# Edge stage: source indices kept resident in SBUF and handed to the gathers by GpSimd copies, with the index semaphores and the GpSimd loop rewritten

A Trainium2 kernel in raw Bass, reviewed for correctness before it was run.

## The reference

~~~python
import numpy as np
import jax
import jax.numpy as jnp
def _softmax(x, axis=-1):
    return jax.nn.softmax(x, axis=axis)
def _gelu(x):
    return jax.nn.gelu(x, approximate=True)
def _silu(x):
    return jax.nn.silu(x)
def _sigmoid(x):
    return jax.nn.sigmoid(x)
def _layernorm(x, axis=-1, eps=1e-05):
    m = jnp.mean(x, axis=axis, keepdims=True)
    v = jnp.var(x, axis=axis, keepdims=True)
    return (x - m) / jnp.sqrt(v + eps)
def _scatter_add(tgt, idx, src, axis=0):
    return tgt.at[idx].add(src)
def _segment_sum(src, seg, n):
    return jax.ops.segment_sum(src, seg, n)
kernel_name = 'mk_gnn_resnorm_d2_gnn_r8_eefc10'
def setup_inputs(seed: int=0):
    np.random.seed(seed)
    _w = jnp.asarray
    def _rec_inputs():
        import jax
        import jax.numpy as jnp
        _gk = jax.random.key(seed)
        x = -0.0003713 + 1 * jax.random.normal(jax.random.fold_in(_gk, 1), (6250, 256), jnp.float32)
        src = jax.random.randint(jax.random.fold_in(_gk, 2), (200000,), 0, 6250, jnp.int32)
        dst = jnp.minimum((6250 * jax.random.uniform(jax.random.fold_in(_gk, 3), (200000,)) ** 2.0).astype(jnp.int32), 49999)
        _o = jnp.argsort(dst, stable=True)
        src = src[_o]
        dst = dst[_o]
        edge_attr_64 = 0.000151818 + 1.00006 * jax.random.normal(jax.random.fold_in(_gk, 11), (200000, 64), jnp.float32)
        edge_weight = jax.random.uniform(jax.random.fold_in(_gk, 13), (200000,), jnp.float32, 0.0, 4.99999)
        return (x, src, dst, edge_attr_64, edge_weight)
    x, src, dst, edge_attr_64, edge_weight = _rec_inputs()
    def _L0_gnn_setup():
        import jax, jax.numpy as jnp
        import numpy as np
        N, IN_CH, HEADS, OUT_CH, E = (6250, 256, 4, 64, 100000)
        key = jax.random.key(seed)
        k1, k2, k3, k4, k5 = jax.random.split(key, 5)
        x = jax.random.normal(k1, (N, IN_CH), dtype=jnp.float32)
        edge_index = jax.random.randint(k2, (2, E), 0, N, dtype=jnp.int64)
        bw = float(np.sqrt(6.0 / (IN_CH + HEADS * OUT_CH)))
        ba = float(np.sqrt(6.0 / (HEADS + OUT_CH)))
        weight = jax.random.uniform(k3, (IN_CH, HEADS * OUT_CH), jnp.float32, -bw, bw)
        attn_l = jax.random.uniform(k4, (HEADS, OUT_CH), jnp.float32, -ba, ba)
        attn_r = jax.random.uniform(k5, (HEADS, OUT_CH), jnp.float32, -ba, ba)
        return {'x': x, 'edge_index': edge_index, 'weight': weight, 'attn_l': attn_l, 'attn_r': attn_r}
    _L0_gnn_all = _L0_gnn_setup()
    _L0_gnn_in = {k: v for k, v in _L0_gnn_all.items() if k in ('weight', 'attn_l', 'attn_r')}
    del _L0_gnn_all
    def _L1_gnn_setup():
        import jax, jax.numpy as jnp
        import numpy as np
        H = 256
        R = 64
        N = 2500
        E = 40000
        CUTOFF_LO = 0.0
        CUTOFF_UP = 5.0
        LN_EPS = 1e-05
        def _layernorm(x, g, b):
            mu = jnp.mean(x, axis=-1, keepdims=True)
            var = jnp.var(x, axis=-1, keepdims=True)
            return (x - mu) * jax.lax.rsqrt(var + LN_EPS) * g + b
        def _cosine_cutoff(r):
            c = 0.5 * (jnp.cos(r * (jnp.pi / CUTOFF_UP)) + 1.0)
            return c * (r < CUTOFF_UP).astype(r.dtype)
        key = jax.random.key(seed)
        ks = jax.random.split(key, 16)
        def xavier(k, shape):
            fan_in, fan_out = (shape[1], shape[0])
            lim = np.sqrt(6.0 / (fan_in + fan_out))
            return jax.random.uniform(k, shape, jnp.float32, -lim, lim)
        x = jax.random.normal(ks[0], (N, H), jnp.float32)
        edge_index = jax.random.randint(ks[1], (2, E), 0, N, jnp.int64)
        edge_weight = jax.random.uniform(ks[2], (E,), jnp.float32, 0.0, CUTOFF_UP)
        edge_attr = jax.random.normal(ks[3], (E, R), jnp.float32)
        return {'x': x, 'edge_index': edge_index, 'edge_weight': edge_weight, 'edge_attr': edge_attr, 'ln_g': jnp.ones((H,), jnp.float32), 'ln_b': jnp.zeros((H,), jnp.float32), 'Wq': xavier(ks[4], (H, H)), 'bq': jnp.zeros((H,), jnp.float32), 'Wk': xavier(ks[5], (H, H)), 'bk': jnp.zeros((H,), jnp.float32), 'Wv': xavier(ks[6], (H, H)), 'bv': jnp.zeros((H,), jnp.float32), 'Wo': xavier(ks[7], (H, H)), 'bo': jnp.zeros((H,), jnp.float32), 'Wdk': xavier(ks[8], (H, R)), 'bdk': jnp.zeros((H,), jnp.float32), 'Wdv': xavier(ks[9], (H, R)), 'bdv': jnp.zeros((H,), jnp.float32)}
    _L1_gnn_all = _L1_gnn_setup()
    _L1_gnn_in = {k: v for k, v in _L1_gnn_all.items() if k in ('ln_g', 'ln_b', 'Wq', 'bq', 'Wk', 'bk', 'Wv', 'bv', 'Wo', 'bo', 'Wdk', 'bdk', 'Wdv', 'bdv')}
    del _L1_gnn_all
    return {'x': x, 'src': src, 'dst': dst, 'edge_attr_64': edge_attr_64, 'edge_weight': edge_weight, 'L0_gnn_weight': _L0_gnn_in['weight'], 'L0_gnn_attn_l': _L0_gnn_in['attn_l'], 'L0_gnn_attn_r': _L0_gnn_in['attn_r'], 'L1_gnn_ln_g': _L1_gnn_in['ln_g'], 'L1_gnn_ln_b': _L1_gnn_in['ln_b'], 'L1_gnn_Wq': _L1_gnn_in['Wq'], 'L1_gnn_bq': _L1_gnn_in['bq'], 'L1_gnn_Wk': _L1_gnn_in['Wk'], 'L1_gnn_bk': _L1_gnn_in['bk'], 'L1_gnn_Wv': _L1_gnn_in['Wv'], 'L1_gnn_bv': _L1_gnn_in['bv'], 'L1_gnn_Wo': _L1_gnn_in['Wo'], 'L1_gnn_bo': _L1_gnn_in['bo'], 'L1_gnn_Wdk': _L1_gnn_in['Wdk'], 'L1_gnn_bdk': _L1_gnn_in['bdk'], 'L1_gnn_Wdv': _L1_gnn_in['Wdv'], 'L1_gnn_bdv': _L1_gnn_in['bdv']}
def reference(x, src, dst, edge_attr_64, edge_weight, L0_gnn_weight, L0_gnn_attn_l, L0_gnn_attn_r, L1_gnn_ln_g, L1_gnn_ln_b, L1_gnn_Wq, L1_gnn_bq, L1_gnn_Wk, L1_gnn_bk, L1_gnn_Wv, L1_gnn_bv, L1_gnn_Wo, L1_gnn_bo, L1_gnn_Wdk, L1_gnn_bdk, L1_gnn_Wdv, L1_gnn_bdv):
    import jax
    import jax.numpy as jnp
    def _L0_gnn_ref(x, edge_index, weight, attn_l, attn_r):
        import jax, jax.numpy as jnp
        import numpy as np
        N, IN_CH, HEADS, OUT_CH, E = (6250, 256, 4, 64, 100000)
        heads, out_ch = attn_l.shape
        n = x.shape[0]
        xt = jnp.matmul(x, weight).reshape(-1, heads, out_ch)
        row, col = (edge_index[0], edge_index[1])
        alpha_l = jnp.einsum('ehd,hd->eh', xt[row], attn_l)
        alpha_r = jnp.einsum('ehd,hd->eh', xt[col], attn_r)
        alpha = jax.nn.softmax(jax.nn.leaky_relu(alpha_l + alpha_r, 0.01), axis=1)
        tmp = jnp.einsum('nh,nhd->nd', alpha[:n], xt[col[:n]])
        out = jnp.broadcast_to(tmp[:, None, :], (n, heads, out_ch))
        return out.reshape(n, heads * out_ch)
    def _L1_gnn_ref(x, edge_index, edge_weight, edge_attr, ln_g, ln_b, Wq, bq, Wk, bk, Wv, bv, Wo, bo, Wdk, bdk, Wdv, bdv):
        import jax, jax.numpy as jnp
        import numpy as np
        H = 256
        R = 64
        N = 2500
        E = 40000
        CUTOFF_LO = 0.0
        CUTOFF_UP = 5.0
        LN_EPS = 1e-05
        def _layernorm(x, g, b):
            mu = jnp.mean(x, axis=-1, keepdims=True)
            var = jnp.var(x, axis=-1, keepdims=True)
            return (x - mu) * jax.lax.rsqrt(var + LN_EPS) * g + b
        def _cosine_cutoff(r):
            c = 0.5 * (jnp.cos(r * (jnp.pi / CUTOFF_UP)) + 1.0)
            return c * (r < CUTOFF_UP).astype(r.dtype)
        src = edge_index[0]
        dst = edge_index[1]
        x_norm = _layernorm(x, ln_g, ln_b)
        q = x_norm @ Wq.T + bq
        k = x_norm @ Wk.T + bk
        v = x_norm @ Wv.T + bv
        dk = jax.nn.silu(edge_attr @ Wdk.T + bdk)
        dv = jax.nn.silu(edge_attr @ Wdv.T + bdv)
        q_i = q[dst]
        k_j = k[src]
        v_j = v[src]
        attn = jnp.sum(q_i * k_j * dk, axis=1)
        attn = jax.nn.silu(attn) * _cosine_cutoff(edge_weight)
        msg = v_j * dv * attn[:, None]
        agg = jax.ops.segment_sum(msg, dst, num_segments=x.shape[0])
        out = agg @ Wo.T + bo
        return x + out
    edge_index = jnp.stack([src, dst])
    x = _layernorm(x + _L0_gnn_ref(x, edge_index, L0_gnn_weight, L0_gnn_attn_l, L0_gnn_attn_r), axis=-1)
    x = _layernorm(x + _L1_gnn_ref(x, edge_index, edge_weight, edge_attr_64, L1_gnn_ln_g, L1_gnn_ln_b, L1_gnn_Wq, L1_gnn_bq, L1_gnn_Wk, L1_gnn_bk, L1_gnn_Wv, L1_gnn_bv, L1_gnn_Wo, L1_gnn_bo, L1_gnn_Wdk, L1_gnn_bdk, L1_gnn_Wdv, L1_gnn_bdv), axis=-1)
    return x
_drawn_inputs = setup_inputs
def setup_inputs(seed=0):
    import zlib
    import numpy as np
    out = dict(_drawn_inputs(seed))
    spreads = {'L1_gnn_ln_g': (1.0, 0.2),
     'L1_gnn_ln_b': (0.0, 0.1),
     'L1_gnn_bq': (0.0, 0.1),
     'L1_gnn_bk': (0.0, 0.1),
     'L1_gnn_bv': (0.0, 0.1),
     'L1_gnn_bo': (0.0, 0.396),
     'L1_gnn_bdk': (0.0, 0.1),
     'L1_gnn_bdv': (0.0, 0.1)}
    factors = {}
    for name, (base, spread) in spreads.items():
        noise = np.random.default_rng([zlib.crc32(name.encode()), seed]).standard_normal(out[name].shape)
        drawn = base * np.exp(spread * noise) if base else spread * noise
        out[name] = jnp.asarray(drawn.astype(out[name].dtype))
    for name, factor in factors.items():
        out[name] = (out[name] * factor).astype(out[name].dtype)
    return out
~~~

## The kernel before

This version passed the check below.

Parts that the change does not touch are left out, as marked.

~~~python
import math
from contextlib import ExitStack
import concourse.bass as bass
from concourse import mybir
P = 128
F32 = mybir.dt.float32
F32R = mybir.dt.float32r
BF16 = mybir.dt.bfloat16
I32 = mybir.dt.int32
U32 = mybir.dt.uint32
ALU = mybir.AluOpType
ACT = mybir.ActivationFunctionType
AX = mybir.AxisListType
EPS = 1e-5
BIASED = 20
SLOPE = 0.01
CUTOFF = 5.0
H = 256
HEADS = 4
DH = H // HEADS
R = 64
LOT = 10
GROUP = 4
SPAN = P * GROUP
BLOCK_TILES = 16
BLOCK = P * BLOCK_TILES
def gnn_kernel(nc, x, x_turned, src_tiles, dst_tiles, edge_weight_tiles, src_first, dst_first, attr_groups, n_edges,
               weight, attn_l, attn_r, ln_g, ln_b, wqkv_t, bqkv, wo_t, bo, wd_t, bd, out):
    N = x.shape[0]
    BLOCKS = src_tiles.shape[1] // BLOCK_TILES
    TILES = -(-N // P)
    NP = (TILES + 1) * P
    FULL, REST = N // P, N % P
    TAB = H + 2 * HEADS
    SPARE_TILES, SPARE_ROWS = divmod(BLOCKS * BLOCK - n_edges, P)
    assert SPARE_TILES <= BLOCKS
    xt_tab = nc.dram_tensor("xt_tab", (TILES * P, TAB), F32, kind="Internal").ap()
    left_tab = nc.dram_tensor("left_tab", (TILES * P, HEADS), F32, kind="Internal").ap()
    q_tab = nc.dram_tensor("q_tab", (NP, 2 * H), F32, kind="Internal").ap()
    kv_tab = nc.dram_tensor("kv_tab", (TILES * P, 2 * H), F32, kind="Internal").ap()
    sum_tab = nc.dram_tensor("sum_tab", (NP, H), F32, kind="Internal").ap()
    with ExitStack() as top:
        def keep(name, shape, dt):
            return top.enter_context(nc.sbuf_tensor(name, shape, dt))
# ... lines 45 to 68 left out
        with nc.cleanup_on_exit(), ExitStack() as ctx:
            def sb(name, shape, dt):
                return ctx.enter_context(nc.sbuf_tensor(name, shape, dt))
            def psum(name, shape, dt):
                return ctx.enter_context(nc.psum_tensor(name, shape, dt))
            def sem(name):
                return nc.alloc_semaphore(name=name)
# ... lines 76 to 78 left out
            SLOTS = 6
# ... lines 80 to 118 left out
            PAIRS = range(0, TILES, 2)
            LOTS = LOT // 2
            stored = [sem(f"stored{j}") for j in range(LOTS)]
            projected, projected_copied = sem("projected"), sem("projected_copied")
            with nc.Block() as block:
# ... lines 124 to 156 left out
                def _(pool):
                    nc.gpsimd.memset(ident[:], 0.0).then_inc(ident_zero, 1)
                    pool.wait_ge(ident_zero, 1)
                    nc.gpsimd.affine_select(out=ident[:], in_=ident[:], compare_op=ALU.not_equal, fill=1.0,
                                            base=0, pattern=[[-1, P]], channel_multiplier=1).then_inc(ident_ready, 1)
                    if REST:
                        nc.gpsimd.memset(x_sb[:, FULL, :], 0.0)
                        nc.gpsimd.memset(x_t[:, :, N:TILES * P], 0.0).then_inc(pad_zero, 1)
                    nc.gpsimd.memset(ident_bf[:], 0.0).then_inc(ident_zero, 1)
                    pool.wait_ge(ident_zero, 2)
                    nc.gpsimd.affine_select(out=ident_bf[:], in_=ident_bf[:], compare_op=ALU.not_equal, fill=1.0,
                                            base=0, pattern=[[-1, P]], channel_multiplier=1).then_inc(ident_ready, 1)
                    nc.gpsimd.iota(iota_i[:], pattern=[[1, P]], base=0, channel_multiplier=0).then_inc(iota_ready, 1)
                    nc.gpsimd.iota(steps_i[:], pattern=[[P, 64]], base=0, channel_multiplier=0).then_inc(iota_ready, 1)
                    pool.dma_start(wd_raw[0:R, :], wd_t).then_inc(wd_landed, 16)
                    pool.dma_start(wd_raw[R:P, :], wd_t).then_inc(wd_landed, 16)
# ... lines 173 to 180 left out
                    nc.gpsimd.partition_all_reduce(all_ends[:].rearrange("p a b -> p (a b)"), ends[:].rearrange("p a b -> p (a b)"),
                                                   P, bass.bass_isa.ReduceOp.max).then_inc(all_ready, 1)
                    pool.wait_ge(small_landed, 16 * 4)
                    nc.gpsimd.tensor_scalar(bo_half[:], bo_rep[:], half_one[:], no_shift[:], ALU.mult, ALU.add).then_inc(half_ready, 1)
                    pool.wait_ge(half_ready, 1)
                @block.scalar
# ... lines 187 to 311 left out
        edge_stage(nc, dict(
            ident_bf=ident_bf, iota=iota, steps=steps, src_tiles=src_tiles, dst_f=dst_f, cut=cut, window_f=window_f, walk=walk, total=total,
            wd_hi_lo=wd_hi_lo, wd_bias=wd_bias, q_tab=q_tab, kv_tab=kv_tab, sum_tab=sum_tab, attr_groups=attr_groups,
            high=high, low=low, q_win=q_win, hot=hot, hot_t=hot_t, weighed_hot=weighed_hot, NP=NP, N=N, BLOCKS=BLOCKS))
        output_stage(nc, dict(
            x_sb=x_sb, ident=ident, wo=wo, bo_half=bo_half, sum_tab=sum_tab, out=out, N=N))
class Scope:
    def __init__(self, nc, ctx, prefix):
        self.nc, self.ctx, self.prefix = nc, ctx, prefix
    def sb(self, name, shape, dt):
        return self.ctx.enter_context(self.nc.sbuf_tensor(self.prefix + name, shape, dt))
    def psum(self, name, shape, dt):
        return self.ctx.enter_context(self.nc.psum_tensor(self.prefix + name, shape, dt))
    def sem(self, name):
        return self.nc.alloc_semaphore(name=self.prefix + name)
    def sems(self, name, n):
        return [self.sem(f"{name}{j}") for j in range(n)]
def layer0(nc, shared):
# ... lines 330 to 332 left out
    C = 5
    HEAD = (2, 3, 3, 4)
    EARLY = len(HEAD)
    LATER, LAST = divmod(TILES - sum(HEAD), C)
    SIZES = HEAD + (C,) * LATER + ((LAST,) if LAST else ())
    CHUNKS = len(SIZES)
    STARTS = [sum(SIZES[:g]) for g in range(CHUNKS)]
    assert sum(SIZES) == TILES
    CHUNK_OF = [g for g in range(CHUNKS) for _ in range(SIZES[g])]
    RING = 2 * C
    DST_RING = 3 * C
    OUT = 6
    SLOTS = 3
    with nc.cleanup_on_exit(), ExitStack() as ctx:
        scope = Scope(nc, ctx, "l0_")
        sb, psum, sem, sems = scope.sb, scope.psum, scope.sem, scope.sems
        by_src = sb("by_src", [P, TILES, HEADS], F32)
        by_dst = sb("by_dst", [P, DST_RING, TAB], F32)
# ... lines 351 to 376 left out
        kv_ps = psum("kv_ps", [P, SLOTS, 2 * H], F32)
        src_landed, dst_landed, x_landed = sems("src_landed", CHUNKS), sems("dst_landed", CHUNKS), sems("x_landed", CHUNKS)
        scored, leaked, topped, centred, exped, totalled, inverted, alpha_ready = (
            sem(n) for n in ("scored", "leaked", "topped", "centred", "exped", "totalled", "inverted", "alpha_ready"))
# ... lines 381 to 385 left out
        turned, turned_copied, q_done, kv_done, q_high, q_low, kv_copied = (
            sem(n) for n in ("turned", "turned_copied", "q_done", "kv_done", "q_high", "q_low", "kv_copied"))
        q_stored, kv_stored = sems("q_stored", OUT), sems("kv_stored", OUT)
        ones_ready, biased = sem("ones_ready"), sem("biased")
        def chunk(g):
            return range(STARTS[g], STARTS[g] + SIZES[g]) if 0 <= g < CHUNKS else range(0)
        def rows(t):
            return slice(t * P, (t + 1) * P)
        zeroed = sem("zeroed")
        blank = [range(a, min(a + 2, TILES + 1)) for a in range(0, TILES + 1, 2)]
        def x_loads(g):
            return len({(t + 1) * P <= x.shape[0] for t in chunk(g)})
        with nc.Block() as block:
            @block.gpsimd
            def _(pool):
                for g in range(CHUNKS):
                    for t in chunk(g):
                        pool.indirect_dma_start(by_src[:, t, :], None, left_tab,
                                                bass.IndirectOffsetOnAxis(ap=first_idx[:, 0, t:t + 1], axis=0)).then_inc(src_landed[g], 16)
                    for t in chunk(g):
                        if t >= DST_RING:
                            pool.wait_ge(weighed_ready, t - DST_RING + 1)
                        pool.indirect_dma_start(by_dst[:, t % DST_RING, :], None, xt_tab,
                                                bass.IndirectOffsetOnAxis(ap=first_idx[:, 1, t:t + 1], axis=0)).then_inc(dst_landed[g], 16)
                for g in range(CHUNKS):
                    for i, t in enumerate(chunk(g)):
                        pool.wait_ge(normed_ready, t + 1)
                        nc.gpsimd.tensor_scalar(x_sb[:, t, :], x_sb[:, t, :], rstd[:, g, 0, i:i + 1], shift[:, g, 0, i:i + 1],
                                                ALU.mult, ALU.add).then_inc(x1_ready, 1)
                        if t >= TILES - BIASED // 2:
                            first = 2 * (t - TILES + BIASED // 2)
                            pool.wait_ge(x1_ready, first + 2)
                            for u in (first, first + 1):
                                nc.gpsimd.tensor_tensor(x_sb[:, u, :], x_sb[:, u, :], bo_half[:], ALU.add).then_inc(biased, 1)
                pool.wait_ge(x1_ready, TILES)
                pool.wait_ge(biased, BIASED)
# ... lines 422 to 536 left out
            def _(dve):
# ... lines 538 to 640 left out
                for g in range(CHUNKS + 1):
# ... lines 642 to 650 left out
                    if g < CHUNKS:
                        mix(g, leaving[1:3])
                        invert(g)
                        shifts(g)
                        if g < EARLY:
                            scores(g + 1)
                            centre(g + 1)
                    else:
                        queries(leaving[1:3])
                    queries(leaving[3:4])
                queries(late)
                queries(range(TILES, TILES + 3))
class Visits:
    KINDS = {"cur": (3, 1), "prev": (2, 1), "prev2": (1, 1), "now16": (16, 16), "next16": (32, 16), "now32": (32, 32), "late32": (16, 32)}
    def __init__(self, eng, name, kinds):
        self.eng, self.kinds = eng, kinds.split()
        self.cur, self.prev, self.prev2, self.now16, self.next16, self.now32, self.late32 = (
            eng.alloc_register(f"{name}_{x}") if x in self.kinds else None
            for x in ("cur", "prev", "prev2", "now16", "next16", "now32", "late32"))
        for register, kind in self.registers():
            eng.reg_mov(register, self.KINDS[kind][0])
    def registers(self):
        every = {"cur": self.cur, "prev": self.prev, "prev2": self.prev2, "now16": self.now16, "next16": self.next16,
                 "now32": self.now32, "late32": self.late32}
        return [(every[kind], kind) for kind in self.kinds]
    def of(self, c, lag):
        return self.cur if c >= lag else self.prev
    def of_last(self, c, lag):
        assert c >= lag
        return self.prev
    def before(self, c, lag):
        return self.prev if c >= lag else self.prev2
    def step(self):
        for register, kind in self.registers():
            self.eng.reg_add(register, register, self.KINDS[kind][1])
def edge_stage(nc, shared):
    ident_bf, iota, steps, src_tiles, dst_f, cut, window_f, walk, total, wd_hi_lo, wd_bias = (
        shared[n] for n in ("ident_bf", "iota", "steps", "src_tiles", "dst_f", "cut", "window_f", "walk", "total", "wd_hi_lo", "wd_bias"))
    q_tab, kv_tab, sum_tab, attr_groups, NP, N, BLOCKS = (
        shared[n] for n in ("q_tab", "kv_tab", "sum_tab", "attr_groups", "NP", "N", "BLOCKS"))
    high, low, q_win, hot, hot_t, weighed_hot = (shared[n] for n in ("high", "low", "q_win", "hot", "hot_t", "weighed_hot"))
    G = GROUP
    GROUPS = BLOCK_TILES // G
    HALF = BLOCK_TILES // 2
    with nc.cleanup_on_exit(), ExitStack() as ctx:
        scope = Scope(nc, ctx, "e_")
        sb, psum, sem, sems = scope.sb, scope.psum, scope.sem, scope.sems
        attr = sb("attr", [P, GROUPS, SPAN], F32)
        idx = sb("idx", [P, BLOCK_TILES], I32)
        kv = sb("kv", [P, BLOCK_TILES, 2 * H], F32)
        q_next = sb("q_next", [P, 2 * H], F32)
        place = sb("place", [P, BLOCK_TILES], BF16)
        gated = sb("gated", [P, BLOCK_TILES, 2 * H], F32)
        gate = sb("gate", [P, G, 2 * H], F32)
        dot = sb("dot", [P, BLOCK_TILES], F32)
        silu_dot = sb("silu_dot", [P, BLOCK_TILES], F32)
        cut_now = sb("cut_now", [P, BLOCK_TILES], F32)
        attn = sb("attn", [P, BLOCK_TILES], F32)
        sums = sb("sums", [P, H], F32)
        prior = sb("prior", [P, H], F32)
        gate_ps = psum("gate_ps", [P, G, 2 * H], F32)
        q_ps = psum("q_ps", [P, G, H], F32)
        hot_ps = psum("hot_ps", [P, 2 * G, P], BF16)
        sum_ps = psum("sum_ps", [P, 2 * H], F32)
        attr_landed, idx_landed, q_landed = sems("attr_landed", GROUPS), sems("idx_landed", 2), sem("q_landed")
        q_ready, idx_free = sem("q_ready"), sems("idx_free", 2)
        kv_landed = [sems(f"kv_landed{i}_", 2) for i in range(GROUPS)]
        stored, prior_landed, all_stored = sem("stored"), sem("prior_landed"), sem("all_stored")
        high_ready, low_ready, hot_ready, turned, hot_t_ready = (
            sems(n, GROUPS) for n in ("high_ready", "low_ready", "hot_ready", "turned", "hot_t_ready"))
        gate_done, silu_ready, q_done, gated_ready, dotted, weighed_ready = (
            [sems(f"{n}{i}_", 2) for i in range(GROUPS)]
            for n in ("gate_done", "silu_ready", "q_done", "gated_ready", "dotted", "weighed_ready"))
        silu_dot_ready, attn_ready, summed = (sems(n, GROUPS) for n in ("silu_dot_ready", "attn_ready", "summed"))
        place_ready, cut_ready, sums_ready = sem("place_ready"), sem("cut_ready"), sem("sums_ready")
        go, row_ready, rest_zero, pool_ready, act_ready, dve_ready = (
            sem(n) for n in ("go", "row_ready", "rest_zero", "pool_ready", "act_ready", "dve_ready"))
        FEW = 2
        first_row = sb("first_row", [FEW, 1], I32)
        def visits(eng, t):
            return eng.value_load(walk[0:1, 0, bass.ds(t, 1)], min_val=1, max_val=-(-N // P))
        def all_visits(eng):
            return eng.value_load(total[0:1, 0:1], min_val=BLOCKS, max_val=BLOCKS * -(-N // P))
        def window_row(eng, first, r):
            return nc.s_assert_within(first + r * P, 0, NP - P,
                                      skip_runtime_bounds_check_because="a window starts at or below the largest dst")
        def slot(c, lag):
            return (c - lag) % GROUPS
        def pair(s, p):
            return slice(s * G + 2 * p, s * G + 2 * p + 2)
        def preset(eng, group, lag):
            for i, s in enumerate(group):
                eng.sem_inc(s, 2 if i + lag < GROUPS else 1)
        with nc.Block() as block:
            @block.sync
            def _(sp):
                visit = Visits(sp, "sp_e", "prev prev2 now16 next16")
                row_before, row_before2 = sp.alloc_register("sp_row_before"), sp.alloc_register("sp_row_before2")
                sp.reg_mov(row_before, 0)
                sp.reg_mov(row_before2, 0)
                def load_attr(c, t):
                    sp.wait_ge(go, 1)
                    sp.wait_ge(low_ready[c], visit.prev)
                    part = attr_groups[bass.ds(t * (GROUPS * R) + c * R, R), :]
                    sp.dma_start(attr[0:R, c, :], part).then_inc(attr_landed[c], 16)
                    sp.dma_start(attr[R:P, c, :], part).then_inc(attr_landed[c], 16)
                def load_idx(half, t):
                    sp.wait_ge(go, 1)
                    sp.wait_ge(idx_free[half], visit.prev)
                    sp.dma_start(idx[:, half * HALF:(half + 1) * HALF],
                                 src_tiles[:, bass.ds(t * BLOCK_TILES + half * HALF, HALF)]).then_inc(idx_landed[half], 16)
                def rows_of(register):
                    row = nc.s_assert_within(sp.snap(register), 0, NP - P,
                                             skip_runtime_bounds_check_because="it is a window's first row")
                    return sum_tab[bass.ds(row, P), :]
                def store_sums(taken, register):
                    sp.wait_ge(go, 1)
                    sp.wait_ge(sums_ready, taken)
                    sp.dma_start(rows_of(register), sums[:]).then_inc(stored, 16)
                def load_prior(register):
                    sp.wait_ge(go, 1)
                    sp.wait_ge(stored, visit.now16)
                    sp.dma_start(prior[:], rows_of(register)).then_inc(prior_landed, 16)
                with sp.Fori(0, BLOCKS) as t:
                    n = visits(sp, t)
                    node = sp.value_load(walk[0:1, 1, bass.ds(t, 1)], min_val=0, max_val=N - 1)
                    with sp.Fori(0, n) as r:
                        sp.wait_ge(go, 1)
                        sp.wait_ge(q_ready, visit.prev)
                        sp.dma_start(q_next[:], q_tab[bass.ds(window_row(sp, node, r), P), :]).then_inc(q_landed, 16)
                        load_idx(0, t)
                        load_attr(0, t)
                        load_attr(1, t)
                        load_idx(1, t)
                        load_attr(2, t)
                        load_attr(3, t)
                        store_sums(visit.prev2, row_before2)
                        load_prior(row_before)
                        sp.reg_mov(row_before2, row_before)
                        sp.reg_mov(row_before, window_row(sp, node, r))
                        visit.step()
                store_sums(visit.prev2, row_before2)
                load_prior(row_before)
                store_sums(visit.prev, row_before)
                sp.wait_ge(stored, visit.next16)
                sp.sem_inc(all_stored, 1)
            @block.gpsimd
            def _(pool):
                visit = Visits(pool, "pool_e", "cur prev now16 now32 late32")
                pool.sem_inc(go, 1)
                pool.sem_inc(idx_free[0], 2)
                pool.sem_inc(idx_free[1], 1)
                FREED = 3
                AHEAD = 10
                def gather(k):
                    pool.indirect_dma_start(kv[:, k, :], None, kv_tab,
                                            bass.IndirectOffsetOnAxis(ap=idx[:, k:k + 1], axis=0)).then_inc(kv_landed[k // G][k % G // 2], 16)
                def gather_half(half):
                    pool.wait_ge(go, 1)
                    pool.wait_ge(idx_landed[half], visit.now16)
                    for k in range(half * HALF, (half + 1) * HALF):
                        if k % 2 == 0:
                            nearer = (k - AHEAD) % BLOCK_TILES
                            pool.wait_ge(go, 1)
                            pool.wait_ge(gated_ready[nearer // G][nearer % G // 2], visit.of(k, AHEAD))
                            pool.wait_ge(go, 1)
                            pool.wait_ge(gated_ready[k // G][k % G // 2], visit.prev)
                        gather(k)
                        if k == half * HALF + FREED - 1:
                            before = 1 - half
                            for s in (2 * before, 2 * before + 1):
                                for p in range(2):
                                    pool.wait_ge(kv_landed[s][p], visit.now32 if half else visit.late32)
                            pool.sem_inc(idx_free[before], 1)
                nc.gpsimd.memset(first_row[:], 0).then_inc(row_ready, 1)
                nc.gpsimd.memset(kv[:, 2 * G:3 * G, :], 0.0).then_inc(pool_ready, 1)
                pool.wait_ge(row_ready, 1)
                pool.wait_ge(pool_ready, 1)
                pool.wait_ge(rest_zero, 1)
                for k in range(2 * G, BLOCK_TILES, 2):
                    pool.indirect_dma_start(kv[0:FEW, k, :], None, kv_tab,
                                            bass.IndirectOffsetOnAxis(ap=first_row[:], axis=0)).then_inc(kv_landed[k // G][k % G // 2], 16)
                with pool.Fori(0, all_visits(pool)):
                    gather_half(0)
                    gather_half(1)
                    visit.step()
            @block.tensor
            def _(pe):
                visit = Visits(pe, "pe_e", "cur prev prev2")
                preset(pe, turned, 0)
                for p in range(2):
                    preset(pe, [s[p] for s in gate_done], 1)
                    preset(pe, [s[p] for s in q_done], 1)
                preset(pe, summed, 4)
                def segment_sum(c, p):
                    pe.wait_ge(weighed_ready[c][p], visit.prev)
                    if c == 0 and p == 0:
                        pe.wait_ge(sums_ready, visit.prev2)
                    for k in (2 * p, 2 * p + 1):
                        last = nc.tensor.matmul(sum_ps[:, 0:H], weighed_hot[:, c % 2, k, :], gated[:, c * G + k, H:2 * H],
                                                start=(c == 0 and k == 0), stop=(c == GROUPS - 1 and k == G - 1))
                    if p == 1:
                        last.then_inc(summed[c], 1)
                def gates(c, p):
                    s = slot(c, 1)
                    if p == 0:
                        pe.wait_ge(low_ready[s], visit.of(c, 1))
                    pe.wait_ge(silu_ready[slot(c, 2)][p], visit.of(c, 2))
                    for k in (2 * p, 2 * p + 1):
                        cols = slice(k * P, (k + 1) * P)
                        nc.tensor.matmul(gate_ps[:, k, :], high[:, s % 2, cols], wd_hi_lo[:], start=True, stop=False)
                        last = nc.tensor.matmul(gate_ps[:, k, :], low[:, s % 2, cols], wd_bias[:], start=False, stop=True)
                    last.then_inc(gate_done[s][p], 1)
                def turn_hot(c):
                    pe.wait_ge(hot_ready[c], visit.cur)
                    pe.wait_ge(hot_t_ready[slot(c, 1)], visit.of(c, 1))
                    for k in range(G):
                        last = nc.tensor.transpose(hot_ps[:, k, :], hot[:, c, :, k], ident_bf[:])
                    last.then_inc(turned[c], 1)
                def gather_q(c, p, of):
                    s = slot(c, 1)
                    if p == 0:
                        pe.wait_ge(hot_t_ready[s], of(c, 1))
                        if s == 0:
                            pe.wait_ge(q_ready, visit.cur)
                    pe.wait_ge(dotted[slot(c, 2)][p], of(c, 2))
                    for k in (2 * p, 2 * p + 1):
                        nc.tensor.matmul(q_ps[:, k, :], hot_t[:, s % 2, k, :], q_win[:, 0:H], start=True, stop=False)
                        last = nc.tensor.matmul(q_ps[:, k, :], hot_t[:, s % 2, k, :], q_win[:, H:2 * H], start=False, stop=True)
                    last.then_inc(q_done[s][p], 1)
                pe.wait_ge(dve_ready, 1)
                with pe.Fori(0, all_visits(pe)):
                    for c in range(GROUPS):
                        segment_sum(c, 0)
                        gates(c, 0)
# ... lines 886 to 888 left out
                        of = visit.of
                        if c == GROUPS - 1:
                            visit.step()
                            of = visit.of_last
                        gather_q(c, 0, of)
                        gather_q(c, 1, of)
                for c in range(GROUPS):
                    for p in range(2):
                        segment_sum(c, p)
# ... lines 898 to 901 left out
            def _(act):
                visit = Visits(act, "act_e", "cur prev prev2 now16 now32")
                preset(act, high_ready, 0)
                preset(act, hot_t_ready, 0)
                preset(act, silu_dot_ready, 3)
                act.sem_inc(q_ready, 2)
                for p in range(2):
                    preset(act, [s[p] for s in silu_ready], 1)
# ... lines 910 to 914 left out
                def round_attr(c):
                    act.wait_ge(attr_landed[c], visit.now32)
                    act.wait_ge(gate_done[slot(c, 2)][1], visit.of(c, 2))
                    nc.scalar.copy(high[:, c % 2, :], attr[:, c, :]).then_inc(high_ready[c], 1)
# ... lines 919 to 923 left out
                def take_window():
                    act.wait_ge(q_landed, visit.now16)
                    act.wait_ge(q_done[GROUPS - 1][1], visit.prev)
                    nc.scalar.copy(q_win[:], q_next[:]).then_inc(q_ready, 1)
                def weigh(c):
                    s = slot(c, 3)
                    act.wait_ge(attn_ready[s], visit.of(c, 3))
                    if c == 0:
                        act.wait_ge(summed[GROUPS - 1], visit.prev2)
                    else:
                        act.wait_ge(summed[c - 1], visit.prev)
                    for k in range(G):
                        last = nc.scalar.activation(weighed_hot[:, s % 2, k, :], hot[:, s, :, k], ACT.Copy, scale=attn[:, s * G + k:s * G + k + 1])
                        if k % 2:
                            last.then_inc(weighed_ready[s][k // 2], 1)
                def copy_hot(c):
                    act.wait_ge(turned[c], visit.cur)
                    act.wait_ge(q_done[slot(c, 2)][1], visit.of(c, 2))
                    nc.scalar.copy(hot_t[:, c % 2, :, :], hot_ps[:, 0:G, :]).then_inc(hot_t_ready[c], 1)
# ... lines 943 to 946 left out
                act.wait_ge(dve_ready, 1)
                with act.Fori(0, all_visits(act)):
                    for c in range(GROUPS):
                        silu_of_dot(c)
                        round_attr(c)
# ... lines 952 to 956 left out
                        silu(c, 1)
                    visit.step()
                for c in range(GROUPS - 1):
                    silu_of_dot(c)
                    if c == 0:
# ... lines 962 to 965 left out
            def _(dve):
                nc.vector.memset(kv[:, 3 * G:BLOCK_TILES, :], 0.0).then_inc(rest_zero, 1)
                visit = Visits(dve, "dve_e", "cur prev now16 now32 late32")
                preset(dve, low_ready, 0)
                preset(dve, hot_ready, 0)
                preset(dve, attn_ready, 3)
                for p in range(2):
                    preset(dve, [s[p] for s in gated_ready], 2)
                    preset(dve, [s[p] for s in dotted], 2)
                dve.sem_inc(place_ready, 2)
                dve.sem_inc(cut_ready, 2)
                nc.vector.memset(sums[:], 0.0).then_inc(sums_ready, 1)
                for t in (dot, silu_dot, attn, cut_now):
# ... lines 979 to 982 left out
                def gate_rows(c, p):
                    s = slot(c, 2)
                    dve.wait_ge(kv_landed[s][p], visit.now32 if c >= 2 else visit.late32)
                    dve.wait_ge(silu_ready[s][p], visit.of(c, 2))
                    nc.vector.tensor_tensor(gated[:, pair(s, p), :], kv[:, pair(s, p), :], gate[:, 2 * p:2 * p + 2, :],
# ... lines 988 to 998 left out
                def attend(c):
                    s = slot(c, 3)
                    cols = slice(s * G, (s + 1) * G)
                    if c == 3:
                        dve.wait_ge(cut_ready, visit.cur)
                    dve.wait_ge(silu_dot_ready[s], visit.of(c, 3))
                    nc.vector.tensor_tensor(attn[:, cols], silu_dot[:, cols], cut_now[:, cols], ALU.mult).then_inc(attn_ready[s], 1)
                def one_hot(c):
                    dve.wait_ge(weighed_ready[c][1], visit.prev)
                    if c == 0:
                        dve.wait_ge(place_ready, visit.cur)
                    nc.vector.tensor_tensor(hot[:, c, :, :], iota[:], place[:, c * G:(c + 1) * G].unsqueeze(1).broadcast_to([P, P, G]),
                                            ALU.is_equal).then_inc(hot_ready[c], 1)
                def low_attr(c):
                    dve.wait_ge(high_ready[c], visit.cur)
                    nc.vector.tensor_tensor(low[0:R, c % 2, :], attr[0:R, c, :], high[0:R, c % 2, :], ALU.subtract).then_inc(low_ready[c], 1)
                def take_sums():
                    dve.wait_ge(stored, visit.now16)
                    dve.wait_ge(go, 1)
                    dve.wait_ge(prior_landed, visit.now16)
                    dve.wait_ge(summed[GROUPS - 1], visit.prev)
                    nc.vector.tensor_tensor(sums[:], sum_ps[:, 0:H], prior[:], ALU.add).then_inc(sums_ready, 1)
                dve.wait_ge(dve_ready, 1)
                dve.wait_ge(pool_ready, 1)
                dve.wait_ge(act_ready, 1)
                gate_rows(0, 0)
                with dve.Fori(0, BLOCKS) as t:
                    n = visits(dve, t)
                    with dve.Fori(0, n) as r:
                        for c in range(GROUPS):
                            if c:
                                gate_rows(c, 0)
                            else:
                                dve.wait_ge(hot_ready[GROUPS - 1], visit.prev)
                                nc.vector.tensor_scalar(place[:], dst_f[:, bass.ds(t * BLOCK_TILES, BLOCK_TILES)], window_f[:, bass.ds(t, 1)],
                                                        steps[:, bass.ds(r, 1)], ALU.subtract, ALU.subtract).then_inc(place_ready, 1)
                            if c == 0:
                                dot_rows(c, 0)
                                one_hot(c)
                            else:
                                one_hot(c)
                                dot_rows(c, 0)
                            gate_rows(c, 1)
                            attend(c)
                            low_attr(c)
                            if c == GROUPS - 1:
                                take_sums()
                            dot_rows(c, 1)
                            if c == 2:
                                dve.wait_ge(attn_ready[GROUPS - 1], visit.prev)
                                nc.vector.tensor_copy(cut_now[:], cut[:, bass.ds(t * BLOCK_TILES, BLOCK_TILES)]).then_inc(cut_ready, 1)
                        visit.step()
                        gate_rows(0, 0)
                for c in range(GROUPS - 1):
                    if c == 1:
                        gate_rows(c, 0)
# ... lines 1055 to 1060 left out
def output_stage(nc, shared):
    x_sb, ident, wo, bo_half, sum_tab, out, N = (
        shared[n] for n in ("x_sb", "ident", "wo", "bo_half", "sum_tab", "out", "N"))
    COUNT = -(-N // P)
    SLOTS = 3
    C = 6
    NORM_LAG = 4
# ... lines 1068 to 1080 left out
    piece_of = {t: i for i, part in enumerate(pieces) for t in part}
    with nc.cleanup_on_exit(), ExitStack() as ctx:
        scope = Scope(nc, ctx, "o_")
        sb, psum, sem, sems = scope.sb, scope.psum, scope.sem, scope.sems
        sums = sb("sums", [P, COUNT, H], F32)
        sums_t = sb("sums_t", [P, SLOTS, 2 * P], F32)
# ... lines 1087 to 1093 left out
        out_ps = psum("out_ps", [P, SLOTS, 512], F32)
        landed, stored = sems("landed", len(pieces)), sem("stored")
        rest_ready = sem("rest_ready")
        turned, turned_copied, done, sum_ready, stat_ready, result_ready = (
# ... lines 1098 to 1100 left out
        def span(part):
            return slice(part[0], part[-1] + 1)
        with nc.Block() as block:
            @block.sync
            def _(sp):
# ... lines 1106 to 1112 left out
                sp.wait_ge(stored, 16 * COUNT)
            @block.gpsimd
            def _(pool):
                for t in range(BIASED, COUNT):
                    pool.wait_ge(turned, t - BIASED + 1)
                    nc.gpsimd.tensor_tensor(x_sb[:, t, :], x_sb[:, t, :], bo_half[:], ALU.add).then_inc(rest_ready, 1)
            @block.tensor
            def _(pe):
# ... lines 1121 to 1209 left out
def kernel(x, src, dst, edge_attr_64, edge_weight, L0_gnn_weight, L0_gnn_attn_l, L0_gnn_attn_r, L1_gnn_ln_g, L1_gnn_ln_b,
           L1_gnn_Wq, L1_gnn_bq, L1_gnn_Wk, L1_gnn_bk, L1_gnn_Wv, L1_gnn_bv, L1_gnn_Wo, L1_gnn_bo,
           L1_gnn_Wdk, L1_gnn_bdk, L1_gnn_Wdv, L1_gnn_bdv):
    import concourse.bacc as bacc
    import numpy as np
    from concourse.bass_utils import run_bass_kernel_spmd
    x = np.ascontiguousarray(x)
# ... lines 1217 to 1224 left out
    def by_tile(values):
        return np.ascontiguousarray(np.asarray(values)[order].reshape(blocks * BLOCK_TILES, P).T)
    def by_group(values):
        return np.ascontiguousarray(np.asarray(values)[order].reshape(-1, SPAN, R).transpose(0, 2, 1).reshape(-1, SPAN))
# ... lines 1229 to 1247 left out
    args = {n: nc.dram_tensor(f"{n}_dram", v.shape, mybir.dt.from_np(v.dtype), kind="ExternalInput").ap() for n, v in arrays.items()}
    out = nc.dram_tensor("out_dram", x.shape, F32, kind="ExternalOutput").ap()
# ... lines 1250 to 1253 left out
~~~

## The change

The edge stage used to fetch sixteen columns of source indices from DRAM on every visit, in two halves, on the sync queue. This version loads the whole `src_tiles` table once into `idx_all`. GpSimd then copies eight columns at a time into the small `idx` tile that the indirect gathers read. This removes two small DMAs per visit from the sync queue and the `idx_free` handshake between the two engines. The GpSimd loop becomes a nest over blocks and visits, so that it knows which block's columns to copy.

~~~diff
--- before.py
+++ after.py
@@ -695,8 +695,9 @@
     with nc.cleanup_on_exit(), ExitStack() as ctx:
         scope = Scope(nc, ctx, "e_")
         sb, psum, sem, sems = scope.sb, scope.psum, scope.sem, scope.sems
         attr = sb("attr", [P, GROUPS, SPAN], F32)
+        idx_all = sb("idx_all", [P, BLOCKS * BLOCK_TILES], I32)
         idx = sb("idx", [P, BLOCK_TILES], I32)
         kv = sb("kv", [P, BLOCK_TILES, 2 * H], F32)
         q_next = sb("q_next", [P, 2 * H], F32)
         place = sb("place", [P, BLOCK_TILES], BF16)
@@ -711,10 +712,10 @@
         gate_ps = psum("gate_ps", [P, G, 2 * H], F32)
         q_ps = psum("q_ps", [P, G, H], F32)
         hot_ps = psum("hot_ps", [P, 2 * G, P], BF16)
         sum_ps = psum("sum_ps", [P, 2 * H], F32)
-        attr_landed, idx_landed, q_landed = sems("attr_landed", GROUPS), sems("idx_landed", 2), sem("q_landed")
-        q_ready, idx_free = sem("q_ready"), sems("idx_free", 2)
+        attr_landed, idx_landed, q_landed = sems("attr_landed", GROUPS), sem("idx_landed"), sem("q_landed")
+        q_ready, idx_ready = sem("q_ready"), sems("idx_ready", 2)
         kv_landed = [sems(f"kv_landed{i}_", 2) for i in range(GROUPS)]
         stored, prior_landed, all_stored = sem("stored"), sem("prior_landed"), sem("all_stored")
         high_ready, low_ready, hot_ready, turned, hot_t_ready = (
             sems(n, GROUPS) for n in ("high_ready", "low_ready", "hot_ready", "turned", "hot_t_ready"))
@@ -753,13 +754,8 @@
                     sp.wait_ge(low_ready[c], visit.prev)
                     part = attr_groups[bass.ds(t * (GROUPS * R) + c * R, R), :]
                     sp.dma_start(attr[0:R, c, :], part).then_inc(attr_landed[c], 16)
                     sp.dma_start(attr[R:P, c, :], part).then_inc(attr_landed[c], 16)
-                def load_idx(half, t):
-                    sp.wait_ge(go, 1)
-                    sp.wait_ge(idx_free[half], visit.prev)
-                    sp.dma_start(idx[:, half * HALF:(half + 1) * HALF],
-                                 src_tiles[:, bass.ds(t * BLOCK_TILES + half * HALF, HALF)]).then_inc(idx_landed[half], 16)
                 def rows_of(register):
                     row = nc.s_assert_within(sp.snap(register), 0, NP - P,
                                              skip_runtime_bounds_check_because="it is a window's first row")
                     return sum_tab[bass.ds(row, P), :]
@@ -770,19 +766,18 @@
                 def load_prior(register):
                     sp.wait_ge(go, 1)
                     sp.wait_ge(stored, visit.now16)
                     sp.dma_start(prior[:], rows_of(register)).then_inc(prior_landed, 16)
+                sp.dma_start(idx_all[:], src_tiles).then_inc(idx_landed, 16)
                 with sp.Fori(0, BLOCKS) as t:
                     n = visits(sp, t)
                     node = sp.value_load(walk[0:1, 1, bass.ds(t, 1)], min_val=0, max_val=N - 1)
                     with sp.Fori(0, n) as r:
                         sp.wait_ge(go, 1)
                         sp.wait_ge(q_ready, visit.prev)
                         sp.dma_start(q_next[:], q_tab[bass.ds(window_row(sp, node, r), P), :]).then_inc(q_landed, 16)
-                        load_idx(0, t)
                         load_attr(0, t)
                         load_attr(1, t)
-                        load_idx(1, t)
                         load_attr(2, t)
                         load_attr(3, t)
                         store_sums(visit.prev2, row_before2)
                         load_prior(row_before)
@@ -795,46 +790,47 @@
                 sp.wait_ge(stored, visit.next16)
                 sp.sem_inc(all_stored, 1)
             @block.gpsimd
             def _(pool):
-                visit = Visits(pool, "pool_e", "cur prev now16 now32 late32")
+                visit = Visits(pool, "pool_e", "cur prev late32")
                 pool.sem_inc(go, 1)
-                pool.sem_inc(idx_free[0], 2)
-                pool.sem_inc(idx_free[1], 1)
-                FREED = 3
                 AHEAD = 10
                 def gather(k):
                     pool.indirect_dma_start(kv[:, k, :], None, kv_tab,
                                             bass.IndirectOffsetOnAxis(ap=idx[:, k:k + 1], axis=0)).then_inc(kv_landed[k // G][k % G // 2], 16)
-                def gather_half(half):
-                    pool.wait_ge(go, 1)
-                    pool.wait_ge(idx_landed[half], visit.now16)
+                def gather_half(half, t):
+                    for s in (2 * half, 2 * half + 1):
+                        for p in range(2):
+                            pool.wait_ge(go, 1)
+                            pool.wait_ge(kv_landed[s][p], visit.late32)
+                    nc.gpsimd.tensor_copy(idx[:, half * HALF:(half + 1) * HALF],
+                                          idx_all[:, bass.ds(t * BLOCK_TILES + half * HALF, HALF)]).then_inc(idx_ready[half], 1)
                     for k in range(half * HALF, (half + 1) * HALF):
                         if k % 2 == 0:
                             nearer = (k - AHEAD) % BLOCK_TILES
                             pool.wait_ge(go, 1)
                             pool.wait_ge(gated_ready[nearer // G][nearer % G // 2], visit.of(k, AHEAD))
                             pool.wait_ge(go, 1)
                             pool.wait_ge(gated_ready[k // G][k % G // 2], visit.prev)
+                        if k == half * HALF:
+                            pool.wait_ge(go, 1)
+                            pool.wait_ge(idx_ready[half], visit.prev)
                         gather(k)
-                        if k == half * HALF + FREED - 1:
-                            before = 1 - half
-                            for s in (2 * before, 2 * before + 1):
-                                for p in range(2):
-                                    pool.wait_ge(kv_landed[s][p], visit.now32 if half else visit.late32)
-                            pool.sem_inc(idx_free[before], 1)
                 nc.gpsimd.memset(first_row[:], 0).then_inc(row_ready, 1)
                 nc.gpsimd.memset(kv[:, 2 * G:3 * G, :], 0.0).then_inc(pool_ready, 1)
                 pool.wait_ge(row_ready, 1)
                 pool.wait_ge(pool_ready, 1)
                 pool.wait_ge(rest_zero, 1)
                 for k in range(2 * G, BLOCK_TILES, 2):
                     pool.indirect_dma_start(kv[0:FEW, k, :], None, kv_tab,
                                             bass.IndirectOffsetOnAxis(ap=first_row[:], axis=0)).then_inc(kv_landed[k // G][k % G // 2], 16)
-                with pool.Fori(0, all_visits(pool)):
-                    gather_half(0)
-                    gather_half(1)
-                    visit.step()
+                pool.wait_ge(idx_landed, 16)
+                with pool.Fori(0, BLOCKS) as t:
+                    n = visits(pool, t)
+                    with pool.Fori(0, n):
+                        gather_half(0, t)
+                        gather_half(1, t)
+                        visit.step()
             @block.tensor
             def _(pe):
                 visit = Visits(pe, "pe_e", "cur prev prev2")
                 preset(pe, turned, 0)
~~~

## The check

The check is the build for the chip, then a run in the instruction-level simulator with its race detector on. The run must end, and the outputs must be finite and agree with the reference within bounds. The ways it can end:

A. it passes
B. a data race: two accesses to the same memory (SBUF, PSUM or DRAM) that nothing orders, a PSUM bank conflict among them
C. a semaphore race: a wait that different increments can meet, or an increment or clear that is not ordered with a wait and can change what the wait sees
D. deadlock or hang: instructions wait on each other for ever, whether the build finds the cycle, the simulator stops, or the run times out
E. NaN or inf turns up in an output or on the way
F. wrong values: finite, but they differ from the reference by more than the check allows
G. a read of memory that was never written or still holds another tile's data, or an access out of bounds
H. the build refuses the kernel: no space, an operand or instruction that the hardware rules do not allow, or a check of the builder such as low-precision accumulation
I. the chip stops the program with an error

## The review, before the run

**Starting values.** From `KINDS`, `prev` starts at 2 and steps by 1. `late32` starts at 16 and steps by 32. `now32` starts at 32 and steps by 32. On visit v they are 2+v, 16+32v and 32+32v.

**`kv_landed`, the new wait before the copy.** `gather_half` now opens with `pool.wait_ge(kv_landed[s][p], visit.late32)` for `s in (2 * half, 2 * half + 1)`. The aim is that the previous gathers from this half have landed before `idx` is overwritten.
- Each semaphore gains 2 x 16 = 32 per visit.
- The priming loop `for k in range(2 * G, BLOCK_TILES, 2)` issues k = 8, 10, 12, 14. It gives 16 to each of slots 2 and 3 and nothing to slots 0 and 1.
- Half 1: the count before visit v's gathers is 16+32v, which equals `late32`. This is right.
- Half 0: the count before visit v's gathers is 32v, but the wait asks for 16+32v. On visit 0 it asks `kv_landed[0][0]` for 16 while it holds 0.
- The first increment of that semaphore comes from `gather(0)`, which stands behind the wait on the same queue.

The old code respected the difference with `visit.now32 if half else visit.late32`, placed after the gathers concerned. A hidden prime of slots 0 and 1 is ruled out by `gate_rows`. It waits for `now32` on slots 0 and 1, so 32 on visit 0 must mean exactly two gathers from zero. A prime of 16 would let one gather satisfy that wait, in a version that passed.

**`idx_ready`.** The copy does `.then_inc(idx_ready[half], 1)`, and the first gather of the half waits with `pool.wait_ge(idx_ready[half], visit.prev)`. After visit v's copy the count is v+1; the wait asks for v+2. The presets on `idx_free` were removed and no preset of `idx_ready` was added. On visit 0 the count would be 1 against 2. This is a second wait that cannot be met, even if the first were repaired.

**What the other engines do.** DVE gets through slots 2 and 3 on the primes: `gate_rows(0, 0)` and `gate_rows(1, 0)` need 16. It then stops at `gate_rows(2, 0)`, which needs `kv_landed[0][0]` at 32. PE, ACT and SP run dry behind DVE. No engine can release GpSimd.

**Checked and found safe**
- `idx_all` is written by one DMA and read only after `pool.wait_ge(idx_landed, 16)`, the full increment of that DMA.
- Size: 200000 edges in blocks of 2048 give 98 blocks and 1568 columns, or 6272 bytes per partition. The visible edge tiles take about 93 KB and the kept ones roughly 105 KB. That appears to fit the 208 KiB or so that the Trainium skill's page "SBUF — State Buffer" gives as usable, though some allocations are hidden.
- The copy's columns, `t * BLOCK_TILES + half * HALF` for 8, stay inside the 1568. Both tiles are int32 and node numbers below 6250 survive an fp32 path.
- The block and visit nest matches the ones on SP and DVE, and `visits(pool, t)` reads the same `walk` row. `visit.step()` runs once per visit.
- Each `kv` pair is still held by the `gated_ready[k // G]` wait at `visit.prev`, unchanged.
- `cur`, `prev` and `late32` are the only registers GpSimd still uses, and all three are declared.
- The intended write-after-read order on `idx` (all gathers of the half landed before the copy) and read-after-write order (copy before gather) are the right edges. Only the thresholds are wrong.
- No reader of `idx_free` or of the old per-half `idx_landed` remains in the visible code.

**Least trusted place:** the first trip of `gather_half(0, t)`, at the `kv_landed[0][0]` wait, followed by the `idx_ready[0]` wait.

Chances: A 1%, B 1%, C 2%, D 93%, E 0%, F 0%, G 1%, H 2%, I 0%.

Forecast: D.

## The result

The version deadlocked.

~~~text
DeadlockException: Deadlock detected!
simulate(): machine quiescent with 5 timeline(s) still parked — deadlock:
  core 0 I-3734: parked on SemWait { wait: SyncWait { sync_type: semaphore, id: 109, ant_name: Some("e_kv_landed0_0"), wait_mode: sem_ge_reg, wait_value: None, wait_reg: Some("Pool_pool_e_late32") }, receive_overhead_ns: 8 }
  core 0 I-3977: parked on SemWait { wait: SyncWait { sync_type: semaphore, id: 130, ant_name: Some("e_hot_ready2"), wait_mode: sem_ge_reg, wait_value: None, wait_reg: Some("PE_pe_e_cur") }, receive_overhead_ns: 12 }
  core 0 I-4187: parked on SemWait { wait: SyncWait { sync_type: semaphore, id: 164, ant_name: Some("e_gated_ready0_0"), wait_mode: sem_ge_reg, wait_value: None, wait_reg: Some("Activation_act_e_cur") }, receive_overhead_ns: 4 }
  core 0 I-4383: parked on SemWait { wait: SyncWait { sync_type: semaphore, id: 109, ant_name: Some("e_kv_landed0_0"), wait_mode: sem_ge_reg, wait_value: None, wait_reg: Some("DVE_dve_e_now32") }, receive_overhead_ns: 11 }
  core 0 I-5655: parked on SemWait { wait: SyncWait { sync_type: semaphore, id: 126, ant_name: Some("e_low_ready2"), wait_mode: sem_ge_reg, wait_value: None, wait_reg: Some("SP_sp_e_prev") }, receive_overhead_ns: 0 }
  Core 0: PL waits for an instruction of its own.
  The program has branches, so an instruction said to be still to come may never run.
  Core 0: PL is stuck at I-3734 (EventSemaphore): e_kv_landed0_0 (Sem109) is 0 and must be >= 16. PL I-3752 (DMACopy, kernel.py:798) would add 16, but comes 9 instructions after this wait, on the same engine; 1 more instruction would add to it.
  Core 0: SP is stuck at I-5655 (FusedRegOps, just before kernel.py:756): e_low_ready2 (Sem126) is 2 and must be >= 3. DVE I-4397 (TensorTensor, kernel.py:1010) would add 1, but comes 11 instructions after I-4383, where DVE is stuck.
  Core 0: ACT is stuck at I-4187 (EventSemaphore, just before kernel.py:919): e_gated_ready0_0 (Sem164) is 2 and must be >= 3. DVE I-4384 (TensorTensor, kernel.py:983) would add 1, but comes 1 instruction after I-4383, where DVE is stuck.
  Core 0: DVE is stuck at I-4383 (EventSemaphore, just before kernel.py:983): e_kv_landed0_0 (Sem109) is 0 and must be >= 32. PL I-3752 (DMACopy, kernel.py:798) would add 16, but comes 9 instructions after I-3734, where PL is stuck; 1 more instruction would add to it.
  Core 0: PE is stuck at I-3977 (EventSemaphore, just before kernel.py:864): e_hot_ready2 (Sem130) is 2 and must be >= 3. DVE I-4386 (TensorTensor, kernel.py:1006) would add 1, but comes 2 instructions after I-4383, where DVE is stuck.
~~~

## The repair

A later version passed the same check. Against the failing version:

~~~diff
--- before.py
+++ after.py
@@ -785,41 +785,38 @@
                         sp.reg_mov(row_before, window_row(sp, node, r))
                         visit.step()
                 store_sums(visit.prev2, row_before2)
                 load_prior(row_before)
                 store_sums(visit.prev, row_before)
                 sp.wait_ge(stored, visit.next16)
                 sp.sem_inc(all_stored, 1)
             @block.gpsimd
             def _(pool):
-                visit = Visits(pool, "pool_e", "cur prev late32")
+                visit = Visits(pool, "pool_e", "cur prev prev2")
                 pool.sem_inc(go, 1)
                 AHEAD = 10
                 def gather(k):
                     pool.indirect_dma_start(kv[:, k, :], None, kv_tab,
                                             bass.IndirectOffsetOnAxis(ap=idx[:, k:k + 1], axis=0)).then_inc(kv_landed[k // G][k % G // 2], 16)
                 def gather_half(half, t):
-                    for s in (2 * half, 2 * half + 1):
-                        for p in range(2):
-                            pool.wait_ge(go, 1)
-                            pool.wait_ge(kv_landed[s][p], visit.late32)
-                    nc.gpsimd.tensor_copy(idx[:, half * HALF:(half + 1) * HALF],
-                                          idx_all[:, bass.ds(t * BLOCK_TILES + half * HALF, HALF)]).then_inc(idx_ready[half], 1)
-                    for k in range(half * HALF, (half + 1) * HALF):
+                    first = half * HALF
+                    for k in range(first, first + HALF):
                         if k % 2 == 0:
                             nearer = (k - AHEAD) % BLOCK_TILES
                             pool.wait_ge(go, 1)
                             pool.wait_ge(gated_ready[nearer // G][nearer % G // 2], visit.of(k, AHEAD))
                             pool.wait_ge(go, 1)
                             pool.wait_ge(gated_ready[k // G][k % G // 2], visit.prev)
-                        if k == half * HALF:
+                        if k == first:
+                            nc.gpsimd.tensor_copy(idx[:, first:first + HALF],
+                                                  idx_all[:, bass.ds(t * BLOCK_TILES + first, HALF)]).then_inc(idx_ready[half], 1)
                             pool.wait_ge(go, 1)
-                            pool.wait_ge(idx_ready[half], visit.prev)
+                            pool.wait_ge(idx_ready[half], visit.prev2)
                         gather(k)
                 nc.gpsimd.memset(first_row[:], 0).then_inc(row_ready, 1)
                 nc.gpsimd.memset(kv[:, 2 * G:3 * G, :], 0.0).then_inc(pool_ready, 1)
                 pool.wait_ge(row_ready, 1)
                 pool.wait_ge(pool_ready, 1)
                 pool.wait_ge(rest_zero, 1)
                 for k in range(2 * G, BLOCK_TILES, 2):
                     pool.indirect_dma_start(kv[0:FEW, k, :], None, kv_tab,
                                             bass.IndirectOffsetOnAxis(ap=first_row[:], axis=0)).then_inc(kv_landed[k // G][k % G // 2], 16)
~~~

## Which parts matter

Each of these was run through the same check:

- only the part of the repair at lines 801 to 807 (from `for s in (2 * half, 2 * half + 1):`) of the failing version: deadlocked, as before
- the repair without its part at lines 814 to 816 (from `if k == half * HALF:`) of the failing version: deadlocked, as before

## Why

**The fault.** `gather_half` opens, before its copy and before any gather of the half, with `pool.wait_ge(kv_landed[s][p], visit.late32)` for `s in (2 * half, 2 * half + 1)`. For half 0 this asks for gathers that have not been issued.

Code order on GpSimd, first visit:
1. The priming loop `for k in range(2 * G, BLOCK_TILES, 2)` issues k = 8, 10, 12, 14. It adds 16 to each of `kv_landed[2][0]`, `[2][1]`, `[3][0]` and `[3][1]`, and nothing to slots 0 and 1.
2. `gather_half(0, t)` waits for `kv_landed[0][0]` at `late32`, which starts at 16. The semaphore is 0.
3. The copy, the `gated_ready` waits and the `idx_ready` wait follow.
4. `gather(0)`, the first instruction to raise `kv_landed[0][0]`, comes after all of these on the same queue.

GpSimd waits for itself. The tool says so: `e_kv_landed0_0 (Sem109) is 0 and must be >= 16`, and I-3752 "would add 16, but comes 9 instructions after this wait, on the same engine".

In general, before visit v's gathers a semaphore of slots 0 and 1 holds 32v, while `late32` is 16+32v. Slots 2 and 3 hold 16+32v because of the primes, so the same line is right for half 1.

**The other four engines.** DVE, on its first visit, reaches `gate_rows(2, 0)`, which needs `now32` = 32 on `kv_landed[0][0]`. `one_hot(2)`, `low_attr(2)` and the gating of slot 0 stand behind it. PE therefore waits on `e_hot_ready2`, ACT on `e_gated_ready0_0`, and SP on `e_low_ready2`. SP wants 3 from `prev`, so it is on its second visit. All three are consequences.

**A second fault behind the first.** `pool.wait_ge(idx_ready[half], visit.prev)` asks for v+2. One copy per visit gives v+1, and `idx_ready` has no preset. The failing run never reached this wait.

**What the repair does.**
- Lines 801 to 807: the `kv_landed` waits go, and so does the copy at that place.
- Lines 814 to 816: the copy is placed again, after the two `gated_ready` waits of the half's first gather, and the threshold becomes `prev2`, which is v+1.
- The register list swaps `late32` for `prev2`, which the new wait needs. The name `first` is only a shorthand.

**What the part runs show.** Both leave the program without the `kv_landed` wait, without any copy, and with `idx_ready` waited for at `prev`. Nothing then raises `idx_ready`, so both deadlock. Removing the first wait together with the copy is not enough, and the repair's part at lines 814 to 816 is needed. As both runs lose the copy too, they do not isolate the change from `prev` to `prev2`. By count, the copy with `prev` would stop at 1 against 2 (not run).

**Cure, not silence.** The removed wait was meant to keep the copy from overwriting `idx` under earlier gathers. That order now comes through DVE. For k = 0, `nearer` is 6, so the wait on `gated_ready[1][1]` at `prev` means pair 6, 7 of the previous visit has been gated. DVE gates slots 0 and 1 in order, each after its `kv_landed` wait, so all eight gathers have landed. For k = 8, `nearer` is 14, with a preset of 1, and the same holds for half 1.

So the copy's new place matters. At its old place, with the waits deleted, the last `nearer` wait before it covers only pair 4, 5 (half 0) or 12, 13 (half 1). The last pair's gathers would be unordered against the copy (not run).

**Not settled.** The messages of the two part runs are not printed. Keeping the copy where it was, with a wait of 32v for half 0 and `prev2` for `idx_ready`, should also work by count (not run).

## On a chip

It would hang on a chip too: GpSimd would wait on a semaphore that only its own later gathers raise, and the other engines would stop behind it. This rests on the code's order and counts; the Trainium skill's page "Debugging Trainium Hangs" names unsatisfiable semaphore waits as a cause of hangs. No chip run is shown.

## The review in hindsight

The forecast, the engine, the semaphore and both numbers were right. The deciding step was to count `kv_landed` separately for the two halves: "Half 0: the count before visit v's gathers is 32v, but the wait asks for 16+32v." It then placed the first increment behind the wait on the same queue.

It also closed the one escape, a prime of slots 0 and 1 in lines left out, by reading `gate_rows`' thresholds. The second unmet wait, `idx_ready` at `prev`, was found as well. The failing run could not show it, but the repair's `prev2` agrees with the count.

One thing was left undone. The review called the intended edges right and "Only the thresholds are wrong", without asking whether the `gated_ready` waits already gave the order that the new wait was for. They do, provided the copy stands after them, and that is what the passing version uses.

## What to carry to other kernels

When a wait is moved from after the issuing instructions to before them, recompute its threshold on the first trip, separately for each semaphore; a prologue that primes only some of them makes one shared threshold wrong for the rest. When a semaphore takes over another's role, check that the presets its threshold relied on have come along. After finding one unmet wait, count the next ones on the same queue too, because a deadlock report shows only the first.
